# Fusing the sender-side score and value projections of the edge phase into one matmul, with a new PSUM layout, semaphores and evacuation

A Trainium2 kernel in raw Bass, reviewed for correctness before it was run.

## The reference

~~~python
import numpy as np
import jax
import jax.numpy as jnp
def _softmax(x, axis=-1):
    return jax.nn.softmax(x, axis=axis)
def _gelu(x):
    return jax.nn.gelu(x, approximate=True)
def _silu(x):
    return jax.nn.silu(x)
def _sigmoid(x):
    return jax.nn.sigmoid(x)
def _layernorm(x, axis=-1, eps=1e-05):
    m = jnp.mean(x, axis=axis, keepdims=True)
    v = jnp.var(x, axis=axis, keepdims=True)
    return (x - m) / jnp.sqrt(v + eps)
def _scatter_add(tgt, idx, src, axis=0):
    return tgt.at[idx].add(src)
def _segment_sum(src, seg, n):
    return jax.ops.segment_sum(src, seg, n)
kernel_name = 'mk_gnn_resnorm_d1_gnn_r64_372df4'
def setup_inputs(seed: int=0):
    np.random.seed(seed)
    _w = jnp.asarray
    def _rec_inputs():
        import jax
        import jax.numpy as jnp
        _gk = jax.random.key(seed)
        x = -0.000202 + 1 * jax.random.normal(jax.random.fold_in(_gk, 1), (100000, 128), jnp.float32)
        src = jax.random.randint(jax.random.fold_in(_gk, 2), (25000,), 0, 100000, jnp.int32)
        dst = jax.random.randint(jax.random.fold_in(_gk, 3), (25000,), 0, 100000, jnp.int32)
        _o = jnp.argsort(dst, stable=True)
        src = src[_o]
        dst = dst[_o]
        edge_attr_3 = 0.00011001 + 1.00018 * jax.random.normal(jax.random.fold_in(_gk, 11), (25000, 3), jnp.float32)
        edge_weight1 = jax.random.uniform(jax.random.fold_in(_gk, 13), (25000, 1), jnp.float32, 0.0, 1)
        node_vec = jax.random.uniform(jax.random.fold_in(_gk, 14), (100000,), jnp.float32, 0.0, 0.999973)
        return (x, src, dst, edge_attr_3, edge_weight1, node_vec)
    x, src, dst, edge_attr_3, edge_weight1, node_vec = _rec_inputs()
    def _L0_gnn_setup():
        import jax, jax.numpy as jnp
        import numpy as np
        N_NODES = 50000
        N_EDGES = 25000
        HIDDEN = 128
        SPATIAL = 3
        SCORE_HIDDEN = 128
        EPS = 1e-12
        key = jax.random.key(seed)
        ks = jax.random.split(key, 12)
        s = 0.02
        return {'h': jax.random.normal(ks[0], (N_NODES, HIDDEN), dtype=jnp.float32), 'edge_index': jax.random.randint(ks[1], (2, N_EDGES), 0, N_NODES, dtype=jnp.int64), 'rel_pos': jax.random.normal(ks[2], (N_EDGES, SPATIAL), dtype=jnp.float32), 'distance': jax.random.uniform(ks[3], (N_EDGES, 1), dtype=jnp.float32), 'node_weight': jax.random.uniform(ks[4], (N_NODES,), dtype=jnp.float32), 'W1': jax.random.normal(ks[5], (2 * HIDDEN + SPATIAL + 1, SCORE_HIDDEN), dtype=jnp.float32) * s, 'b1': jnp.zeros((SCORE_HIDDEN,), dtype=jnp.float32), 'W2': jax.random.normal(ks[6], (SCORE_HIDDEN, SCORE_HIDDEN), dtype=jnp.float32) * s, 'b2': jnp.zeros((SCORE_HIDDEN,), dtype=jnp.float32), 'W3': jax.random.normal(ks[7], (SCORE_HIDDEN, 1), dtype=jnp.float32) * s, 'b3': jnp.zeros((1,), dtype=jnp.float32), 'Wv': jax.random.normal(ks[8], (HIDDEN, HIDDEN), dtype=jnp.float32) * s}
    _L0_gnn_all = _L0_gnn_setup()
    _L0_gnn_in = {k: v for k, v in _L0_gnn_all.items() if k in ('W1', 'b1', 'W2', 'b2', 'W3', 'b3', 'Wv')}
    del _L0_gnn_all
    return {'x': x, 'src': src, 'dst': dst, 'edge_attr_3': edge_attr_3, 'edge_weight1': edge_weight1, 'node_vec': node_vec, 'L0_gnn_W1': _L0_gnn_in['W1'], 'L0_gnn_b1': _L0_gnn_in['b1'], 'L0_gnn_W2': _L0_gnn_in['W2'], 'L0_gnn_b2': _L0_gnn_in['b2'], 'L0_gnn_W3': _L0_gnn_in['W3'], 'L0_gnn_b3': _L0_gnn_in['b3'], 'L0_gnn_Wv': _L0_gnn_in['Wv']}
def reference(x, src, dst, edge_attr_3, edge_weight1, node_vec, L0_gnn_W1, L0_gnn_b1, L0_gnn_W2, L0_gnn_b2, L0_gnn_W3, L0_gnn_b3, L0_gnn_Wv):
    import jax
    import jax.numpy as jnp
    def _L0_gnn_ref(h, edge_index, rel_pos, distance, node_weight, W1, b1, W2, b2, W3, b3, Wv):
        import jax, jax.numpy as jnp
        import numpy as np
        N_NODES = 50000
        N_EDGES = 25000
        HIDDEN = 128
        SPATIAL = 3
        SCORE_HIDDEN = 128
        EPS = 1e-12
        num_nodes = h.shape[0]
        dst, src = (edge_index[0], edge_index[1])
        edge_feat = jnp.concatenate([h[dst], h[src], rel_pos, distance], axis=-1)
        x = jax.nn.silu(edge_feat @ W1 + b1)
        x = jax.nn.silu(x @ W2 + b2)
        scores = (x @ W3 + b3)[:, 0]
        mx = jax.ops.segment_max(scores, dst, num_segments=num_nodes)
        exp_scores = jnp.exp(scores - mx[dst])
        den = jax.ops.segment_sum(exp_scores, dst, num_segments=num_nodes)
        alpha = exp_scores / (den[dst] + EPS)
        msg = h[src] @ Wv * (alpha * node_weight[src])[:, None]
        out = jax.ops.segment_sum(msg, dst, num_segments=num_nodes)
        return h + out
    edge_index = jnp.stack([src, dst])
    x = _layernorm(x + _L0_gnn_ref(x, edge_index, edge_attr_3, edge_weight1, node_vec, L0_gnn_W1, L0_gnn_b1, L0_gnn_W2, L0_gnn_b2, L0_gnn_W3, L0_gnn_b3, L0_gnn_Wv), axis=-1)
    return x
_drawn_inputs = setup_inputs
def setup_inputs(seed=0):
    import zlib
    import numpy as np
    out = dict(_drawn_inputs(seed))
    spreads = {'L0_gnn_b1': (0.0, 2.0), 'L0_gnn_b2': (0.0, 2.0)}
    factors = {'edge_attr_3': 25.245,
     'edge_weight1': 64.0,
     'node_vec': 3.821,
     'L0_gnn_W1': 8.0,
     'L0_gnn_W2': 22.713,
     'L0_gnn_W3': 8.0}
    for name, (base, spread) in spreads.items():
        noise = np.random.default_rng([zlib.crc32(name.encode()), seed]).standard_normal(out[name].shape)
        drawn = base * np.exp(spread * noise) if base else spread * noise
        out[name] = jnp.asarray(drawn.astype(out[name].dtype))
    for name, factor in factors.items():
        out[name] = (out[name] * factor).astype(out[name].dtype)
    return out
~~~

## The kernel before

This version passed the check below.

Parts that the change does not touch are left out, as marked.

~~~python
from contextlib import ExitStack
import concourse.bass as bass
from concourse import mybir
F32 = mybir.dt.float32
BF16 = mybir.dt.bfloat16
I32 = mybir.dt.int32
ALU = mybir.AluOpType
ACT = mybir.ActivationFunctionType
P = 128
N = 100000
E = 25000
H = 128
TPG = 4
GE = TPG * P
G = -(-E // GE)
EP = G * GE
T = G * TPG
XW = H + 1
RW = 2 * H
BR = 16
BN = P * BR
NB = -(-N // BN)
LASTROW = N - BN
HS_RING, EF_RING, REC_RING, R_RING, X_RING = 6, 4, 3, 12, 4
HK_SEMS, SC_SEMS, Y_SEMS, FAR_RING = 16, 8, 4, 4
ACT_ROWS = 13
BATCH = 4
BT = BATCH * TPG
NBATCH = -(-G // BATCH)
Z_LAG, M_LAG = 9, 8
LAST_STEP = 64
SORTW = 256
SROWS = EP // SORTW
PADV = 3.0e38
HALFN, POSB, NEGB = 50000, 37200, 62799
IDBITS = 15
SORT_STEPS = "s" * 91 + "f" + "s" * 6 + "f" + "s" * 8 + "f" + "s" * 7 + "f" + "s" * 8 + "ffsfs"
SORT_FIRST, SORT_EACH = 8, 3
STEPS = 13
EPS_LN = 1e-5
EPS_DEN = 1e-12
FAR = -1.0e38
SKIP = float(1 << 20)
MAGIC = float(0x5F3759DF)
FLAT = (T + BT) * P
assert SROWS * SORTW == EP and T <= SORTW and EP < 1 << IDBITS and SROWS < P
assert (HALFN - POSB) >> 8 > 0 and NEGB < 255 << 8 and N - POSB < 255 << 8 and (NEGB - HALFN + 1) >> 8 > 0
def sort_plan():
    plan, flips, at = [], [], 0
    while at < len(SORT_STEPS):
# ... lines 51 to 57 left out
        at += n
    return plan, flips
SORT_PLAN, FLIP_TURNS = sort_plan()
TABLE_TURN = len(SORT_PLAN)
HK_FROM = TABLE_TURN + 1
LEAD = 8
B0 = G + 1
assert TABLE_TURN + 1 < G and len(FLIP_TURNS) == 7
def dense_plan():
    first = [1 + 3 * j for j in range(16)]
    return first + [B0 + (k * 9) // 8 for k in range(NB - len(first))]
DSTEP = dense_plan()
SC_FROM = DSTEP[-1] - B0 + 5
def pool_plan():
    order = []
    for g in range(G):
        order.append(("hs", g))
        if g >= HK_FROM:
            order.append(("hk", g - HK_FROM))
# ... lines 77 to 80 left out
    while r < G or sc < G:
# ... lines 82 to 87 left out
        elif sc < G and r >= min(SC_FROM, G):
            order.append(("sc", sc))
            sc += 1
    return order
def group_tiles(b):
    return min(BT, T - b * BT)
def gnn_kernel(nc, x, xw, snd_nat, rcv_nat, id_nat, signs, iota, ef_flat, w1, b1, w2, b2, w3, b3, wv, eye, out):
    rec_d = nc.dram_tensor("rec_d", (EP, RW), F32).ap()
    ef_d = nc.dram_tensor("ef_d", (36, EP), BF16).ap()
    far_d = nc.dram_tensor("far_d", (1, FLAT + P), BF16).ap()
    cont_d = nc.dram_tensor("cont_d", (1, FLAT + P), BF16).ap()
    fixi_d = nc.dram_tensor("fixi_d", (1, T), F32).ap()
    fara_d = nc.dram_tensor("fara_d", (1, T), F32).ap()
    part_d = nc.dram_tensor("part_d", (4, NBATCH * BT), F32).ap()
    yf_d = nc.dram_tensor("yf_d", (T, H), F32).ap()
    yl_d = nc.dram_tensor("yl_d", (T, H), F32).ap()
    with ExitStack() as ctx:
        def sb(name, shape, dt=F32):
            return ctx.enter_context(nc.sbuf_tensor(name, shape, dt))
        def sem(name):
            return ctx.enter_context(nc.semaphore(name))
        ident = sb("ident", [P, P])
        ident16 = sb("ident16", [P, P], BF16)
        w1a = sb("w1a", [P, H])
        w1b = sb("w1b", [P, H])
        w2s = sb("w2s", [P, H])
        wvh = sb("wvh", [P, H])
        wz = sb("wz", [P, 2 * BT - 1])
        w36 = sb("w36", [36, H], BF16)
        bcol = sb("bcol", [P, 3])
        snd_t = sb("snd_t", [P, T], I32)
        id_t = sb("id_t", [P, T], I32)
        kg_t = sb("kg_t", [P, T], I32)
        sidx_t = sb("sidx_t", [P, T], I32)
        kcol = sb("kcol", [P, T])
        kcol16 = sb("kcol16", [P, T], BF16)
        fixi = sb("fixi", [P, 2], I32)
        hk = sb("hk", [P, G, TPG, H])
        region = sb("region", [P, R_RING * TPG * RW])
        xin = sb("xin", [P, X_RING, BR, H])
        hkT = sb("hkT", [P, 2, GE])
        x1 = sb("x1", [P, GE])
# ... lines 130 to 144 left out
        def part(size):
            at[0] += size
            return region[:, at[0] - size:at[0]]
        hs = part(HS_RING * TPG * XW).rearrange("p (r q w) -> p r q w", r=HS_RING, q=TPG)
        hsT = part(2 * GE).rearrange("p (r e) -> p r e", r=2)
        rec = part(REC_RING * TPG * RW).rearrange("p (r q w) -> p r q w", r=REC_RING, q=TPG)
        ef = part(EF_RING * GE // 2).bitcast(BF16).rearrange("p (r e) -> p r e", r=EF_RING)
        sort_a = part(SORTW)
        sort_b = part(SORTW)
# ... lines 154 to 157 left out
        edge = part(32)
        assert at[0] <= R_RING * TPG * RW, at[0]
        hflat = hk[:].rearrange("p g q h -> p (g q h)")
        taken = [0]
        def early(size):
            taken[0] += size
            return hflat[:, taken[0] - size:taken[0]]
        efc = early(4 * T)
        efr = early(4 * T)
# ... lines 167 to 181 left out
        def late(size):
            used[0] += size
            return xflat[:, used[0] - size:used[0]]
        fm = late(4 * T).rearrange("p (k t) -> p k t", k=4)
        fara = late(T)
        cm = late(T + 1)
        cd = late(T + 1)
        cy = late(T + 1)
        fe = late(4 * T).rearrange("p (k t) -> p k t", k=4)
        fv = late(T)
        fw = late(T)
        yfix = late(2 * H).rearrange("p (k h) -> p k h", k=2)
        yrow = late(4 * H).rearrange("p (k h) -> p k h", k=4)
        fixf = late(2)
        bank = [ctx.enter_context(nc.psum_tensor(f"bank{n}", [P, GE], F32)) for n in range(8)]
        S = {n: sem(n) for n in (
            "snd_in", "t_in", "w_in", "wz_in", "wp_ready", "w36_in", "efp_ready", "efp_out", "setup", "consts",
            "T_ready", "hsT_ready", "A_ready", "M_ready", "recA", "recM",
            "flip_ready", "flip_done", "tab_ready", "rows_ready", "rows_out", "fix_in",
            "hkT_done", "hkT_ready", "mm1_done", "x1_ready", "mm2_done", "x2_ready", "score_done", "s_taken",
            "d_ready", "p_ready", "alpha_ready", "alphaT_done", "acol_ready", "krow_ready", "m_ready", "z_ready", "y_done",
            "y_stats", "chain_e", "res_ready", "dstats", "chain_d", "norm_a", "norm_d", "dense_written",
            "parts_ready", "parts_out", "fix_ready", "fixT_done", "fexp_ready", "fexp_done", "fixY_ready", "fixY_done",
            "fix_stats", "chain_f", "fix_res", "fix_out")}
        hs_in = [sem(f"hs_in{r}") for r in range(HS_RING)]
        ef_in = [sem(f"ef_in{r}") for r in range(EF_RING)]
        rec_out = [sem(f"rec_out{r}") for r in range(REC_RING)]
        r_in = [sem(f"r_in{r}") for r in range(R_RING)]
        hk_in = [sem(f"hk_in{r}") for r in range(HK_SEMS)]
        far_in = [sem(f"far_in{r}") for r in range(FAR_RING)]
        x_in = [sem(f"x_in{r}") for r in range(X_RING)]
        stored = [sem(f"stored{r}") for r in range(X_RING)]
        y_out = [sem(f"y_out{r}") for r in range(Y_SEMS)]
        scattered = [sem(f"scattered{r}") for r in range(SC_SEMS)]
        block = ctx.enter_context(nc.Block())
        def wait(eng, s, n):
            if n > 0:
                eng.wait_ge(S[s], n)
        def wait_ring(eng, ring, i, per):
            if i >= 0:
                eng.wait_ge(ring[i % len(ring)], (i // len(ring) + 1) * per)
        def blocks(u):
            return [j for j in range(NB) if DSTEP[j] == u]
        def rows_of(j):
            first = min(j * BN, LASTROW)
            return slice(first, first + BN)
        def batch_of(g):
            return g // BATCH
        def batch_end(b):
            return min(b * BATCH + BATCH, G) - 1
        def chain_turn(b):
            return batch_end(b) + Z_LAG + 1
        def res_turn(g):
            return max(chain_turn(batch_of(g)) + 1 + g % BATCH, g + Z_LAG + BATCH + 1)
        @block.sync
        def _(sp):
            sp.dma_start(snd_t[:], snd_nat).then_inc(S["snd_in"], 16)
            for to, frm in ((efc, ef_flat), (rcv_t, rcv_nat), (idrel, id_nat), (sgn, signs),
                            (lane, iota.to_broadcast((P, SORTW))), (wc[0:4], w1[2 * H:, :])):
                sp.dma_start(to, frm).then_inc(S["t_in"], 16)
            for to, frm in ((ident[:], eye), (w1a[:], w1[0:H, :]), (w1b[:], w1[H:2 * H, :]), (w2s[:], w2),
                            (wvh[:], wv), (bcol[:, 0:1], b1.rearrange("o h -> h o")),
                            (bcol[:, 1:2], b2.rearrange("o h -> h o")), (bcol[:, 2:3], b3.rearrange("o h -> h o"))):
                sp.dma_start(to, frm).then_inc(S["w_in"], 16)
            sp.wait_ge(S["consts"], 1)
            sp.dma_start(wz[:, BT - 1:BT], w3).then_inc(S["wz_in"], 16)
            def load_block(j):
                wait_ring(sp, stored, j - X_RING, 16)
                sp.dma_start(xin[:, j % X_RING], x[rows_of(j), :].rearrange("(p r) h -> p r h", p=P)
                             ).then_inc(x_in[j % X_RING], 16)
            def store_block(j):
                wait(sp, "norm_a", j + 1)
                wait(sp, "norm_d", j + 1)
                if j == NB - 1:
                    wait_ring(sp, stored, j - 1, 16)
                sp.dma_start(out[rows_of(j), :].rearrange("(p r) h -> p r h", p=P), xin[:, j % X_RING]
                             ).then_inc(stored[j % X_RING], 16)
            def dense(u):
                for j in blocks(u - 2):
                    store_block(j)
                for j in blocks(u + 2):
                    load_block(j)
            def load_ef(g):
                wait(sp, "A_ready", g - EF_RING + 1)
                sp.dma_start(ef[0:36, g % EF_RING, :], ef_d[:, g * GE:(g + 1) * GE]).then_inc(ef_in[g % EF_RING], 16)
            for j in blocks(1):
                load_block(j)
            sp.wait_ge(S["wp_ready"], 1)
            for i in range(3):
                for k in range(3):
                    sp.dma_start(w36[12 * i + 4 * k:12 * i + 4 * k + 4, :], wp[0:4, k, :]).then_inc(S["w36_in"], 16)
            sp.wait_ge(S["efp_ready"], 1)
            for i in range(3):
                for k in range(3):
                    sp.dma_start(ef_d[12 * i + 4 * k:12 * i + 4 * k + 4, :].rearrange("f (q e) -> (f q) e", q=32),
                                 efp[:, i, :]).then_inc(S["efp_out"], 16)
            sp.wait_ge(S["efp_out"], 144)
            for g in range(2):
                load_ef(g)
            def write_rec(j):
                wait(sp, "recA", j + 1)
                wait(sp, "recM", j + 1)
                sp.dma_start(rec_d[j * GE:(j + 1) * GE, :].rearrange("(q p) w -> p q w", p=P), rec[:, j % REC_RING]
                             ).then_inc(rec_out[j % REC_RING], 16)
            def sorted_rows():
                sp.wait_ge(S["rows_ready"], 1)
# ... lines 288 to 316 left out
            for s in range(LAST_STEP):
# ... lines 318 to 322 left out
                if B0 + s == DSTEP[-1] + 3:
                    for r in range(X_RING):
                        sp.wait_ge(stored[r], 16 * len(range(r, NB, X_RING)))
                    sp.sem_inc(S["dense_written"], 1)
            sp.dma_start(fara, fara_d.to_broadcast((P, T))).then_inc(S["fix_in"], 16)
            for k, (first, n) in enumerate(((0, P), (P, T - P))):
                sp.dma_start(fixf[0:n, k:k + 1], fixi_d[0:1, first:first + n].rearrange("o t -> t o")).then_inc(S["fix_in"], 16)
            sp.wait_ge(S["parts_ready"], 1)
            for k in range(4):
                sp.dma_start(part_d[k:k + 1, :].rearrange("o (b i) -> i (o b)", i=BT), part4[:, :, k],
                             allow_slow_non_contiguous=True).then_inc(S["parts_out"], 16)
            sp.wait_ge(S["parts_out"], 64)
            for k in range(4):
                sp.dma_start(fm[:, k, :], part_d[k:k + 1, 0:T].to_broadcast((P, T))).then_inc(S["fix_in"], 16)
            for r in range(Y_SEMS):
                sp.wait_ge(y_out[r], 32 * len(range(r, G, Y_SEMS)))
# ... lines 339 to 342 left out
        def _(pool):
            def gather(to, frm, index, done):
                pool.indirect_dma_start(out=to, out_offset=None, in_=frm,
                                        in_offset=bass.IndirectOffsetOnAxis(ap=index, axis=0)).then_inc(done, 16)
            def scatter(frm, index, done):
                pool.indirect_dma_start(out=out, out_offset=bass.IndirectOffsetOnAxis(ap=index, axis=0),
                                        in_=frm, in_offset=None, bounds_check=N - 1, oob_is_err=False).then_inc(done, 16)
            pool.wait_ge(S["snd_in"], 16)
            for kind, g in pool_plan():
                if kind == "hs":
                    wait(pool, "recM", g - HS_RING + 1)
                    for q in range(TPG):
                        t = g * TPG + q
                        gather(hs[:, g % HS_RING, q, :], xw, snd_t[:, t:t + 1], hs_in[g % HS_RING])
                elif kind == "hk":
                    if g == 0:
# ... lines 359 to 365 left out
                elif kind == "r":
                    if g == 0:
                        for r in range(REC_RING):
                            pool.wait_ge(rec_out[r], 16 * len(range(r, G, REC_RING)))
                        pool.wait_ge(S["rows_out"], 64)
                    wait(pool, "z_ready", g - R_RING + 1)
# ... lines 372 to 387 left out
            pool.wait_ge(S["fix_out"], 32)
        @block.scalar
        def _(act):
            def norm(u, lo, hi):
                for j in blocks(u - 1):
                    if lo == 0:
                        wait(act, "chain_d", (j + 1) * STEPS)
                    for n in range(lo, hi):
                        ins = nc.scalar.activation(xin[:, j % X_RING, n, :], xin[:, j % X_RING, n, :], ACT.Identity,
                                                   bias=drs[:, j % 2, 1, n:n + 1], scale=drs[:, j % 2, 0, n:n + 1])
                    if hi == ACT_ROWS:
                        ins.then_inc(S["norm_a"], 1)
            for i in range(B0):
                if i < G:
                    wait(act, "T_ready", i + 1)
                    wait(act, "M_ready", i - 1)
                    nc.scalar.activation(hsT[:, i % 2, :], bank[i % 2][:], ACT.Copy).then_inc(S["hsT_ready"], 1)
                norm(i, 0, 6)
                if i >= 1:
                    j = i - 1
                    wait(act, "A_ready", j + 1)
                    wait_ring(act, rec_out, j - REC_RING, 16)
                    nc.scalar.activation(rec[:, j % REC_RING, :, 0:H], bank[2 + j % 2][:].rearrange("p (q h) -> p q h", q=TPG),
                                         ACT.Copy).then_inc(S["recA"], 1)
                norm(i, 6, ACT_ROWS)
            for s in range(LAST_STEP):
                if s < G:
                    wait(act, "hkT_done", s + 1)
                    wait(act, "mm1_done", s - 1)
                    nc.scalar.activation(hkT[:, s % 2, :], bank[0][:], ACT.Copy).then_inc(S["hkT_ready"], 1)
                norm(B0 + s, 0, 4)
                if 0 <= s - 2 < G:
                    wait(act, "mm2_done", s - 1)
                    wait(act, "score_done", s - 2)
                    nc.scalar.activation(x2[:], bank[2][:], ACT.Silu, bias=bcol[:, 1:2]).then_inc(S["x2_ready"], 1)
                norm(B0 + s, 4, 8)
                if 0 <= s - 1 < G:
                    wait(act, "mm1_done", s)
                    wait(act, "mm2_done", s - 1)
                    nc.scalar.activation(x1[:], bank[1][:], ACT.Silu, bias=bcol[:, 0:1]).then_inc(S["x1_ready"], 1)
                for b in range(NBATCH):
                    if batch_end(b) + 4 == s:
                        n = group_tiles(b)
                        wait(act, "d_ready", b + 1)
                        nc.scalar.activation(soft[0:n, 3, :], soft[0:n, 2, :], ACT.Exp).then_inc(S["p_ready"], 1)
                norm(B0 + s, 8, ACT_ROWS)
                for g in range(G):
                    if res_turn(g) == s:
                        b = batch_of(g)
                        wait(act, "chain_e", (b + 1) * STEPS)
                        wait_ring(act, y_out, g, 32)
                        for q in range(TPG):
                            n = (g % BATCH) * TPG + q
                            ins = nc.scalar.activation(hk[:, g, q, :], hk[:, g, q, :], ACT.Identity,
                                                       scale=ers[:, b % 2, 0, n:n + 1], bias=ers[:, b % 2, 1, n:n + 1])
                        ins.then_inc(S["res_ready"], 1)
            act.wait_ge(S["fexp_ready"], 1)
            nc.scalar.activation(fe, fe, ACT.Exp).then_inc(S["fexp_done"], 1)
            act.wait_ge(S["chain_f"], STEPS)
            for k in range(2):
                ins = nc.scalar.activation(yfix[:, k, :], yfix[:, k, :], ACT.Identity,
# ... lines 449 to 451 left out
        def _(pe):
# ... lines 453 to 456 left out
            def flip(n):
                pe.wait_ge(S["flip_ready"], n + 1)
                if n < 4:
                    for h in range(2):
                        ins = pe.transpose(bank[6 + n % 2][:, h * P:(h + 1) * P], sort_b[:, h * P:(h + 1) * P], ident[:])
                elif n == 4:
                    pe.transpose(bank[6][0:1, 0:P], row["key"][:, 0:1], ident[:])
                    ins = pe.transpose(bank[6][0:1, P:2 * P], row["key"][:, SORTW - 1:SORTW], ident[:])
                elif n == 5:
                    pe.transpose(bank[7][:, 0:1], row["neg"][0:1, 0:P], ident[0:1, 0:1])
                    ins = pe.transpose(bank[7][:, 1:2], row["neg"][0:1, P:2 * P], ident[0:1, 0:1])
                else:
                    for k, name in enumerate(("id", "kg", "sidx", "seg")):
                        for h in range(2):
                            o = (k % 2) * T + h * SROWS
                            ins = pe.transpose(bank[6 + k // 2][:, o:o + SROWS], row[name][0:SROWS, h * P:(h + 1) * P],
                                               ident[0:SROWS, 0:SROWS])
                ins.then_inc(S["flip_done"], 1)
            for i in range(B0):
                if i < G:
                    wait_ring(pe, hs_in, i, 16 * TPG)
                    wait(pe, "hsT_ready", i - 1)
                    for q in range(TPG):
                        ins = pe.transpose(bank[i % 2][:, q * P:(q + 1) * P], hs[:, i % HS_RING, q, 0:H], ident[:])
                    ins.then_inc(S["T_ready"], 1)
                if i >= 1:
                    j = i - 1
                    wait(pe, "hsT_ready", j + 1)
                    wait_ring(pe, ef_in, j, 16)
                    wait(pe, "recA", j - 1)
                    for q in range(TPG):
                        to = bank[2 + j % 2][:, q * P:(q + 1) * P]
                        pe.matmul(to, hsT[:, j % 2, q * P:(q + 1) * P], w1b[:], start=True, stop=False)
                        ins = pe.matmul(to, ef[0:36, j % EF_RING, q * P:(q + 1) * P], w36[:], start=False, stop=True)
                    ins.then_inc(S["A_ready"], 1)
                    wait(pe, "recM", j - 1)
                    for q in range(TPG):
                        ins = pe.matmul(bank[4 + j % 2][:, q * P:(q + 1) * P], hsT[:, j % 2, q * P:(q + 1) * P], wvh[:],
                                        start=True, stop=True)
                    ins.then_inc(S["M_ready"], 1)
                for n, turn in enumerate(FLIP_TURNS):
                    if turn == i:
                        flip(n)
            pe.wait_ge(S["recA"], G)
            pe.wait_ge(S["recM"], G)
            pe.wait_ge(S["tab_ready"], 1)
            for s in range(LAST_STEP):
                if s < G:
                    wait_ring(pe, hk_in, s, 16 * TPG)
                    wait(pe, "hkT_ready", s)
                    for q in range(TPG):
                        ins = pe.transpose(bank[0][:, q * P:(q + 1) * P], hk[:, s, q, :], ident[:])
                    ins.then_inc(S["hkT_done"], 1)
                g = s - Z_LAG
                if 0 <= g < G:
                    wait(pe, "m_ready", g + 1)
                    wait(pe, "y_done", g - 1)
                    for q in range(TPG):
                        ins = pe.matmul(bank[5 + g % 2][:, q * P:(q + 1) * P], m_q[:, g % 2, q, :], rr[:, g % R_RING, q, H:RW],
                                        start=True, stop=True)
                    ins.then_inc(S["z_ready"], 1)
                g = s - 3
                if 0 <= g < G:
# ... lines 520 to 522 left out
                    for q in range(TPG):
                        n = (g % BATCH) * TPG + q
                        ins = pe.matmul(bank[3][0:BT, 0:P], wz[:, BT - 1 - n:2 * BT - 1 - n], x2[:, q * P:(q + 1) * P],
                                        start=(n == 0), stop=(last and q == TPG - 1), skip_group_check=True)
                    ins.then_inc(S["score_done"], 1)
                g = s - 2
                if 0 <= g < G:
                    wait(pe, "x1_ready", g + 1)
                    wait(pe, "x2_ready", g)
                    pe.matmul(bank[2][:], w2s[:], x1[:], start=True, stop=True).then_inc(S["mm2_done"], 1)
                g = s - 1
                if 0 <= g < G:
                    wait(pe, "hkT_ready", g + 1)
                    wait_ring(pe, r_in, g, 16 * TPG)
                    wait(pe, "x1_ready", g)
                    pe.matmul(bank[1][:], w1a[:], hkT[:, g % 2, :], start=True, stop=False, skip_group_check=True)
                    for q in range(TPG):
                        ins = pe.matmul(bank[1][:, q * P:(q + 1) * P], rr[:, g % R_RING, q, 0:H], ident[:], is_transpose=True,
                                        start=False, stop=(q == TPG - 1), skip_group_check=True)
                    ins.then_inc(S["mm1_done"], 1)
                for b in range(NBATCH):
                    if batch_end(b) + 5 == s:
                        n = group_tiles(b)
                        wait(pe, "alpha_ready", b + 1)
                        wait(pe, "acol_ready", b)
                        pe.transpose(bank[7][:, 0:n], soft[0:n, 5, :], ident[0:n, 0:n]).then_inc(S["alphaT_done"], 1)
                g = s - M_LAG
                if 0 <= g < G:
                    wait(pe, "m_ready", g)
                    for q in range(TPG):
                        t = g * TPG + q
                        ins = pe.matmul(bank[4][:, q * P:(q + 1) * P], kcol16[:, t:t + 1].to_broadcast((P, P)), ident16[:],
                                        start=True, stop=True)
                    ins.then_inc(S["krow_ready"], 1)
            pe.wait_ge(S["fix_in"], 16 * 11)
            for k in range(2):
                pe.transpose(bank[k][:, 0:P], yrow[:, 2 * k, :], ident[:])
                ins = pe.transpose(bank[k][:, P:T], yrow[0:T - P, 2 * k + 1, :], ident[0:T - P, 0:T - P])
            ins.then_inc(S["fixT_done"], 1)
            pe.wait_ge(S["fixY_ready"], 1)
            pe.transpose(bank[2][:, 0:P], fv[:, 0:P], ident[:])
            pe.transpose(bank[2][0:T - P, P:2 * P], fv[:, P:T], ident[:]).then_inc(S["fixY_done"], 1)
        @block.vector
        def _(dve):
# ... lines 567 to 575 left out
            vec.memset(cwd[:], 1.0)
            link(vec.memset(cwe[:], 1.0))
            dve.wait_ge(S["t_in"], 96)
            def split(src, rest, to):
                link(vec.tensor_copy(to[:, 0, :], src))
                link(vec.tensor_tensor(rest, src, to[:, 0, :], ALU.subtract))
                link(vec.tensor_copy(to[:, 1, :], rest))
                link(vec.tensor_tensor(rest, rest, to[:, 1, :], ALU.subtract))
                link(vec.tensor_copy(to[:, 2, :], rest))
            split(wc[0:4], wr[0:4], wp[0:4])
            dve.sem_inc(S["wp_ready"], 1)
            split(efc, efr, efp)
            dve.sem_inc(S["efp_ready"], 1)
            dve.wait_ge(S["w_in"], 128)
            vec.tensor_copy(ident16[:], ident[:])
            link(vec.tensor_scalar(wvh[:], wvh[:], 0.5, None, ALU.mult))
            dve.sem_inc(S["consts"], 1)
            def sort():
                vec.tensor_copy(id_i, idrel)
                vec.memset(sort_a, PADV)
                link(vec.tensor_copy(key_f, rcv_t))
                link(vec.tensor_scalar(neg_f, key_f, float(HALFN), None, ALU.is_lt))
                link(vec.tensor_scalar(sgn_f, neg_f, -2.0, 1.0, ALU.mult, ALU.add))
                link(vec.tensor_tensor(key_f, key_f, sgn_f, ALU.mult))
                link(vec.scalar_tensor_tensor(out=key_f, in0=neg_f, scalar=float(NEGB + POSB), in1=key_f, op0=ALU.mult, op1=ALU.add))
                link(vec.tensor_scalar(m_i, key_f, -float(POSB), None, ALU.add))
                link(vec.tensor_scalar(m_i, m_i, IDBITS, None, ALU.logical_shift_left))
                link(vec.tensor_tensor(m_i, m_i, id_i, ALU.bitwise_or))
                link(vec.tensor_tensor(sort_a[:, 0:T], m_i.bitcast(F32), sgn_f, ALU.mult))
                link(vec.tensor_scalar(sort_b, sort_a, sgn[:, 0:1], None, ALU.mult))
                def two(v, j):
                    w = v.rearrange("p (c two j) -> p c two j", two=2, j=j)
                    return w[:, :, 0, :], w[:, :, 1, :]
                def stage(frm, to, j):
                    (lo, hi), (tlo, thi) = two(frm, j), two(to, j)
                    vec.tensor_tensor(tlo, lo, hi, ALU.min)
                    link(vec.tensor_tensor(thi, lo, hi, ALU.max))
                def turned_stage(frm, to, k, j):
                    (lo, hi), (tlo, thi) = two(frm, j), two(to, j)
                    for w in (0, 1):
                        up, dn = (v.rearrange("p (m d n) j -> p m d n j", d=2, n=k // (2 * j)) for v in (lo, hi))
# ... lines 617 to 637 left out
                for m in range(1, 8):
                    link(vec.tensor_scalar(to, frm, sgn[:, m:m + 1], None, ALU.mult))
                    frm, to = to, frm
                    if m <= 5:
# ... lines 642 to 671 left out
                bits = frm.bitcast(I32)
                link(vec.tensor_scalar(row["neg"], frm, 0.0, None, ALU.is_lt))
                link(vec.tensor_scalar(row_i, bits, (1 << IDBITS) - 1, None, ALU.bitwise_and))
                link(vec.tensor_copy(row["id"], row_i))
                link(vec.tensor_scalar(row_i, bits, IDBITS, 0xFFFF, ALU.logical_shift_right, ALU.bitwise_and))
# ... lines 677 to 679 left out
                link(vec.scalar_tensor_tensor(out=row["key"], in0=row["neg"], scalar=float(NEGB - POSB), in1=row["key"],
                                              op0=ALU.mult, op1=ALU.add))
                link(vec.tensor_scalar(row["key"], row["key"], float(POSB), None, ALU.add))
                handed()
                yield
# ... lines 685 to 691 left out
                def tiles(v):
                    return v.rearrange("p (h e) -> p h e", h=2)
                dve.wait_ge(S["flip_done"], 6)
                vec.tensor_copy(nxt[:, 0:SORTW - 1], key[:, 1:SORTW])
# ... lines 696 to 701 left out
                vec.tensor_tensor(same, key, nxt, ALU.is_equal)
                vec.tensor_scalar(row["kg"], key, float(N - 1), None, ALU.min)
                link(vec.tensor_tensor(start[:, 1:SORTW], key[:, 1:SORTW], key[:, 0:SORTW - 1], ALU.not_equal))
                vec.memset(tiles(start)[:, :, 0], 1.0)
                for h in range(2):
                    ins = vec.tensor_scalar(tiles(row["sidx"])[:, h, :], tiles(key)[:, h, :], prev[:, h:h + 1], None, ALU.is_equal)
                link(ins)
                yield
# ... lines 710 to 712 left out
                for h in range(2):
                    vec.tensor_tensor_scan(tiles(row["seg"])[:, h, :], row["zero"][:, 0:P], tiles(row["pos"])[:, h, :], 0.0,
                                           ALU.add, ALU.max)
                vec.tensor_scalar(far16, start, FAR, None, ALU.mult)
                vec.tensor_scalar(cont16, start, -1.0, 1.0, ALU.mult, ALU.add)
                came, whole, ends = edge[:, 6:8], edge[:, 8:10], edge[:, 10:12]
# ... lines 719 to 737 left out
            def chain(stats, n, s, o, w, step_sem, base, gate):
# ... lines 739 to 749 left out
                after(1)
                step(vec.tensor_scalar(ai, vi, 1, None, ALU.logical_shift_right)); yield
                after(2)
                gate()
# ... lines 754 to 788 left out
                        more()
                    ins.then_inc(S["norm_d"], 1)
            network = sort()
            for i in range(B0):
                steps = SORT_PLAN[i] if i < len(SORT_PLAN) else 0
                dense_norm(i)
                dense_stats(i)
                for n in range(steps):
                    if n == 1:
                        more(4)
                    next(network, None)
                    more(2)
                more(6)
                if i >= 1:
                    j = i - 1
                    wait(dve, "M_ready", j + 1)
                    wait_ring(dve, rec_out, j - REC_RING, 16)
                    w = hs[:, j % HS_RING, :, H:H + 1].to_broadcast((P, TPG, H))
                    vec.tensor_tensor(rec[:, j % REC_RING, :, H:RW], bank[4 + j % 2][:].rearrange("p (q h) -> p q h", q=TPG), w,
                                      ALU.mult).then_inc(S["recM"], 1)
                more(99)
            def softmax_first(b):
                n, r = group_tiles(b), b % FAR_RING
                sc, mf, d = soft[0:n, 0, :], soft[0:n, 1, :], soft[0:n, 2, :]
                wait(dve, "score_done", batch_end(b) + 1)
                wait(dve, "alphaT_done", b)
                vec.tensor_scalar(sc, bank[3][0:n, 0:P], bcol[0:n, 2:3], None, ALU.add).then_inc(S["s_taken"], 1)
                more()
                wait_ring(dve, far_in, b, 32)
                dve.wait_ge(S["s_taken"], b + 1)
                link(vec.tensor_tensor_scan(mf, far[0:n, r, 0:P], sc, 0.0, ALU.add, ALU.max))
                link(vec.tensor_tensor_scan(soft[0:n, 4, :][:, ::-1], far[0:n, r, 1:P + 1][:, ::-1], mf[:, ::-1], 0.0, ALU.add, ALU.max))
                vec.tensor_tensor(d, sc, soft[0:n, 4, :], ALU.subtract).then_inc(S["d_ready"], 1)
                vec.tensor_copy(part4[0:n, b, 0:2], soft[0:n, 4, 0:P:P - 1])
            def softmax_second(b):
# ... lines 824 to 827 left out
                link(vec.tensor_tensor_scan(den[:, ::-1], far[0:n, r, 1:P + 1][:, ::-1], df[:, ::-1], 0.0, ALU.add, ALU.max))
                link(vec.tensor_scalar(den, den, EPS_DEN, None, ALU.add))
                vec.tensor_copy(part4[0:n, b, 2:4], den[:, 0:P:P - 1])
                link(vec.reciprocal(df, den))
# ... lines 832 to 919 left out
            dve.wait_ge(S["res_ready"], G)
            for _ in chain(("fix_stats", 1), 2, est[:, 1], ers[:, 1], cwe, "chain_f", 0, lambda: None):
                pass
def kernel(x, src, dst, edge_attr_3, edge_weight1, node_vec, L0_gnn_W1, L0_gnn_b1, L0_gnn_W2, L0_gnn_b2, L0_gnn_W3,
# ... lines 924 to 933 left out
    snd[:E] = dst
    ef = np.zeros((4, EP), np.float32)
    ef[0:3, :E] = np.asarray(edge_attr_3).T
    ef[3, :E] = np.asarray(edge_weight1)[:, 0]
    def nat(a):
        return np.ascontiguousarray(a.reshape(T, P).T)
    def row_signs():
        s = [np.where((np.arange(P) >> m) & 1, -1.0, 1.0) for m in range(7)] + [np.ones(P)]
        return np.stack([s[0]] + [s[m - 1] * s[m] for m in range(1, 8)], 1).astype(np.float32)
    arrays = {
        "x": np.asarray(x),
        "xw": np.concatenate([np.asarray(x), np.asarray(node_vec)[:, None]], axis=1),
        "snd_nat": nat(snd),
        "rcv_nat": nat(rcv),
        "id_nat": nat(np.arange(EP, dtype=np.float32)),
        "signs": row_signs(),
        "iota": (np.arange(SORTW, dtype=np.float32) % P).reshape(1, SORTW),
        "ef_flat": ef.reshape(P, 4 * EP // P),
        "w1": np.asarray(L0_gnn_W1),
        "b1": np.asarray(L0_gnn_b1).reshape(1, H),
        "w2": np.asarray(L0_gnn_W2),
# ... lines 955 to 962 left out
    for name, a in arrays.items():
        a = np.ascontiguousarray(a)
        feed[f"in_{name}"] = a
        args.append(nc.dram_tensor(f"in_{name}", a.shape, mb.dt.from_np(a.dtype), kind="ExternalInput").ap())
    out = nc.dram_tensor("out_rows", (N, H), mb.dt.float32, kind="ExternalOutput").ap()
# ... lines 968 to 971 left out
~~~

## The change

The score projection `w1b` and the halved value projection `wvh` share the stationary operand `hsT`, so they are placed side by side in one 256-column operand, `wsv`. One matmul per tile then replaces two and removes a weight load. Each PSUM bank now holds two tiles of [score | value]. A single semaphore, `AM_ready`, counts half groups, so ScalarE and VectorE can begin evacuating after two tiles instead of four.

~~~diff
--- before.py
+++ after.py
@@ -108,11 +108,10 @@
             return ctx.enter_context(nc.semaphore(name))
         ident = sb("ident", [P, P])
         ident16 = sb("ident16", [P, P], BF16)
         w1a = sb("w1a", [P, H])
-        w1b = sb("w1b", [P, H])
+        wsv = sb("wsv", [P, RW])
         w2s = sb("w2s", [P, H])
-        wvh = sb("wvh", [P, H])
         wz = sb("wz", [P, 2 * BT - 1])
         w36 = sb("w36", [36, H], BF16)
         bcol = sb("bcol", [P, 3])
         snd_t = sb("snd_t", [P, T], I32)
@@ -195,9 +194,9 @@
         fixf = late(2)
         bank = [ctx.enter_context(nc.psum_tensor(f"bank{n}", [P, GE], F32)) for n in range(8)]
         S = {n: sem(n) for n in (
             "snd_in", "t_in", "w_in", "wz_in", "wp_ready", "w36_in", "efp_ready", "efp_out", "setup", "consts",
-            "T_ready", "hsT_ready", "A_ready", "M_ready", "recA", "recM",
+            "T_ready", "hsT_ready", "AM_ready", "recA", "recM",
             "flip_ready", "flip_done", "tab_ready", "rows_ready", "rows_out", "fix_in",
             "hkT_done", "hkT_ready", "mm1_done", "x1_ready", "mm2_done", "x2_ready", "score_done", "s_taken",
             "d_ready", "p_ready", "alpha_ready", "alphaT_done", "acol_ready", "krow_ready", "m_ready", "z_ready", "y_done",
             "y_stats", "chain_e", "res_ready", "dstats", "chain_d", "norm_a", "norm_d", "dense_written",
@@ -219,8 +218,10 @@
                 eng.wait_ge(S[s], n)
         def wait_ring(eng, ring, i, per):
             if i >= 0:
                 eng.wait_ge(ring[i % len(ring)], (i // len(ring) + 1) * per)
+        def pair(j, q):
+            return bank[2 + 2 * (j % 2) + q // 2][:].rearrange("p (two w) -> p two w", two=2)
         def blocks(u):
             return [j for j in range(NB) if DSTEP[j] == u]
         def rows_of(j):
             first = min(j * BN, LASTROW)
@@ -238,10 +239,10 @@
             sp.dma_start(snd_t[:], snd_nat).then_inc(S["snd_in"], 16)
             for to, frm in ((efc, ef_flat), (rcv_t, rcv_nat), (idrel, id_nat), (sgn, signs),
                             (lane, iota.to_broadcast((P, SORTW))), (wc[0:4], w1[2 * H:, :])):
                 sp.dma_start(to, frm).then_inc(S["t_in"], 16)
-            for to, frm in ((ident[:], eye), (w1a[:], w1[0:H, :]), (w1b[:], w1[H:2 * H, :]), (w2s[:], w2),
-                            (wvh[:], wv), (bcol[:, 0:1], b1.rearrange("o h -> h o")),
+            for to, frm in ((ident[:], eye), (w1a[:], w1[0:H, :]), (wsv[:, 0:H], w1[H:2 * H, :]), (w2s[:], w2),
+                            (wsv[:, H:RW], wv), (bcol[:, 0:1], b1.rearrange("o h -> h o")),
                             (bcol[:, 1:2], b2.rearrange("o h -> h o")), (bcol[:, 2:3], b3.rearrange("o h -> h o"))):
                 sp.dma_start(to, frm).then_inc(S["w_in"], 16)
             sp.wait_ge(S["consts"], 1)
             sp.dma_start(wz[:, BT - 1:BT], w3).then_inc(S["wz_in"], 16)
@@ -261,9 +262,9 @@
                     store_block(j)
                 for j in blocks(u + 2):
                     load_block(j)
             def load_ef(g):
-                wait(sp, "A_ready", g - EF_RING + 1)
+                wait(sp, "AM_ready", 2 * (g - EF_RING + 1))
                 sp.dma_start(ef[0:36, g % EF_RING, :], ef_d[:, g * GE:(g + 1) * GE]).then_inc(ef_in[g % EF_RING], 16)
             for j in blocks(1):
                 load_block(j)
             sp.wait_ge(S["wp_ready"], 1)
@@ -399,17 +400,18 @@
                         ins.then_inc(S["norm_a"], 1)
             for i in range(B0):
                 if i < G:
                     wait(act, "T_ready", i + 1)
-                    wait(act, "M_ready", i - 1)
+                    wait(act, "AM_ready", 2 * (i - 1))
                     nc.scalar.activation(hsT[:, i % 2, :], bank[i % 2][:], ACT.Copy).then_inc(S["hsT_ready"], 1)
                 norm(i, 0, 6)
                 if i >= 1:
                     j = i - 1
-                    wait(act, "A_ready", j + 1)
                     wait_ring(act, rec_out, j - REC_RING, 16)
-                    nc.scalar.activation(rec[:, j % REC_RING, :, 0:H], bank[2 + j % 2][:].rearrange("p (q h) -> p q h", q=TPG),
-                                         ACT.Copy).then_inc(S["recA"], 1)
+                    for q in range(0, TPG, 2):
+                        wait(act, "AM_ready", 2 * j + q // 2 + 1)
+                        ins = nc.scalar.activation(rec[:, j % REC_RING, q:q + 2, 0:H], pair(j, q)[:, :, 0:H], ACT.Copy)
+                    ins.then_inc(S["recA"], 1)
                 norm(i, 6, ACT_ROWS)
             for s in range(LAST_STEP):
                 if s < G:
                     wait(act, "hkT_done", s + 1)
@@ -483,18 +485,16 @@
                     j = i - 1
                     wait(pe, "hsT_ready", j + 1)
                     wait_ring(pe, ef_in, j, 16)
                     wait(pe, "recA", j - 1)
-                    for q in range(TPG):
-                        to = bank[2 + j % 2][:, q * P:(q + 1) * P]
-                        pe.matmul(to, hsT[:, j % 2, q * P:(q + 1) * P], w1b[:], start=True, stop=False)
-                        ins = pe.matmul(to, ef[0:36, j % EF_RING, q * P:(q + 1) * P], w36[:], start=False, stop=True)
-                    ins.then_inc(S["A_ready"], 1)
                     wait(pe, "recM", j - 1)
                     for q in range(TPG):
-                        ins = pe.matmul(bank[4 + j % 2][:, q * P:(q + 1) * P], hsT[:, j % 2, q * P:(q + 1) * P], wvh[:],
-                                        start=True, stop=True)
-                    ins.then_inc(S["M_ready"], 1)
+                        to = bank[2 + 2 * (j % 2) + q // 2][:, (q % 2) * RW:(q % 2) * RW + RW]
+                        pe.matmul(to, hsT[:, j % 2, q * P:(q + 1) * P], wsv[:], start=True, stop=False, skip_group_check=True)
+                        ins = pe.matmul(to[:, 0:H], ef[0:36, j % EF_RING, q * P:(q + 1) * P], w36[:], start=False, stop=True,
+                                        skip_group_check=True)
+                        if q % 2:
+                            ins.then_inc(S["AM_ready"], 1)
                 for n, turn in enumerate(FLIP_TURNS):
                     if turn == i:
                         flip(n)
             pe.wait_ge(S["recA"], G)
@@ -587,9 +587,9 @@
             split(efc, efr, efp)
             dve.sem_inc(S["efp_ready"], 1)
             dve.wait_ge(S["w_in"], 128)
             vec.tensor_copy(ident16[:], ident[:])
-            link(vec.tensor_scalar(wvh[:], wvh[:], 0.5, None, ALU.mult))
+            link(vec.tensor_scalar(wsv[:, H:RW], wsv[:, H:RW], 0.5, None, ALU.mult))
             dve.sem_inc(S["consts"], 1)
             def sort():
                 vec.tensor_copy(id_i, idrel)
                 vec.memset(sort_a, PADV)
@@ -800,13 +800,14 @@
                     more(2)
                 more(6)
                 if i >= 1:
                     j = i - 1
-                    wait(dve, "M_ready", j + 1)
                     wait_ring(dve, rec_out, j - REC_RING, 16)
-                    w = hs[:, j % HS_RING, :, H:H + 1].to_broadcast((P, TPG, H))
-                    vec.tensor_tensor(rec[:, j % REC_RING, :, H:RW], bank[4 + j % 2][:].rearrange("p (q h) -> p q h", q=TPG), w,
-                                      ALU.mult).then_inc(S["recM"], 1)
+                    for q in range(0, TPG, 2):
+                        wait(dve, "AM_ready", 2 * j + q // 2 + 1)
+                        w = hs[:, j % HS_RING, q:q + 2, H:H + 1].to_broadcast((P, 2, H))
+                        ins = vec.tensor_tensor(rec[:, j % REC_RING, q:q + 2, H:RW], pair(j, q)[:, :, H:RW], w, ALU.mult)
+                    ins.then_inc(S["recM"], 1)
                 more(99)
             def softmax_first(b):
                 n, r = group_tiles(b), b % FAR_RING
                 sc, mf, d = soft[0:n, 0, :], soft[0:n, 1, :], soft[0:n, 2, :]
~~~

## The check

The check is the build for the chip, then a run in the instruction-level simulator with its race detector on. The run must end, and the outputs must be finite and agree with the reference within bounds. The ways it can end:

A. it passes
B. a data race: two accesses to the same memory (SBUF, PSUM or DRAM) that nothing orders, a PSUM bank conflict among them
C. a semaphore race: a wait that different increments can meet, or an increment or clear that is not ordered with a wait and can change what the wait sees
D. deadlock or hang: instructions wait on each other for ever, whether the build finds the cycle, the simulator stops, or the run times out
E. NaN or inf turns up in an output or on the way
F. wrong values: finite, but they differ from the reference by more than the check allows
G. a read of memory that was never written or still holds another tile's data, or an access out of bounds
H. the build refuses the kernel: no space, an operand or instruction that the hardware rules do not allow, or a check of the builder such as low-precision accumulation
I. the chip stops the program with an error

## The review, before the run

**PSUM banks 2 to 5, ScalarE against VectorE (riskiest).** Before, the score product went to `bank[2 + j % 2]`, read only by ScalarE. The value product went to `bank[4 + j % 2]`, read only by VectorE. Now `pair(j, q)` is `bank[2 + 2 * (j % 2) + q // 2]`, and each bank holds columns A0 | M0 | A1 | M1, each 128 wide.

- ScalarE reads `pair(j, q)[:, :, 0:H]` and VectorE reads `pair(j, q)[:, :, H:RW]`. These are the same 2 KiB bank and the same 128 partitions.
- Both wait on the same value, `2 * j + q // 2 + 1`, so one PE increment releases both. For j = 0, q = 0 both start on bank 2 at `AM_ready` 1.
- ScalarE signals `recA` and VectorE signals `recM`. PE and the later DMA work use them, but neither engine waits for the other within a trip. `rec_out` orders only group j-3.
- The bytes are disjoint. The Trainium skill's PSUM page says that any two of the three engines on one bank and quadrant at once collide, read against read and disjoint columns included.
- VectorE has variable sort work before its read, and that delay is not an ordering. A happens-before check at bank granularity sees an unordered pair on every trip; a timing-based check has G = 49 trips in which to meet an overlap.
- The shown parts of the old kernel give no counterexample, since each bank there has one evacuating engine at a time.

**PE against the readers.** PE waits for `recA` and `recM` at j-1, so groups up to j-2 are evacuated before their two banks are rewritten. While the first bank is drained, PE writes the second. Safe.

**Written bits.** For each q, `start=True` writes 256 columns, then the 36-row matmul adds onto `to[:, 0:H]`. The second q's `start=True` clears the bank's bits only after the first q's accumulation has finished, and the data stay. The value columns never get a `stop=True`, but `skip_group_check=True` is set. `bank[1]` already used an equally partial stop.

**Semaphore counts.** `AM_ready` rises at q = 1 and q = 3, so by 2 per group and 98 in all.
- `load_ef` waits 2(g-3), the end of group g-4, which held that slot.
- The `hsT` copy waits 2(i-1), the end of group i-2, the slot's last reader.
- Evacuation waits 2j+1, then 2j+2. All are right, and only PE increments.

**Deadlock.** The score matmul now also waits for `recM` of earlier groups. PE already needed that value before the value matmul in the same turn, ahead of any flip. PE's waits for `recA` and `recM` still point to an earlier turn, so no cycle appears.

**Completion of split evacuations.** Only the second instruction of each pair increments `recA` or `recM`. Queues are in order, and `norm` already puts its increment on the last activation only.

**Weights.** The two DMAs into `wsv` fill disjoint halves, and `w_in` still totals 8 × 16 = 128. VectorE halves `wsv[:, H:RW]` before `consts`. The old `wvh` matmul needed the same order, so PE's omitted prologue must supply it.

**Shapes, build and numerics.** 256 fp32 columns at offset 0 or 256 stay within one bank. The broadcast `(P, 2, H)` matches the sliced output and input. VectorE has one PSUM tensor input. Dot products and their order are unchanged. No unwritten column is read.

**Phase change.** PE waits for `recA` and `recM` at G before banks 2 to 5 change role.

The least trusted place is the pair of evacuation loops sharing each `pair(j, q)` bank. The remaining doubt is whether the detector counts two reads as a bank conflict.

A 0.29, B 0.62, C 0.01, D 0.02, E 0.01, F 0.02, G 0.01, H 0.01, I 0.01

Forecast: B

## The result

The version failed with a data race.

~~~text
PsumBankConflict: PSUM bank conflict (core 0): DVE READ(bank2) and the earlier Activation READ(bank2) both use PSUM bank 2, partitions 0-31, and nothing orders them: the earlier instruction is Activation instruction #3 and engine DVE is only synchronized with Activation instructions through #1. Two engines may not access one 2048-byte PSUM bank within the same 32-partition quadrant at the same time, reads included and whether or not their bytes overlap (here partitions 0-127 on Activation and 0-127 on DVE): the bank is one single-ported RAM per partition and the hardware does not arbitrate. On trn2 the NEFF runs to completion and NRT reports TRAINIUM_NC_ERROR_TYPE_PSUM_COLLISION (NRT_EXEC_COMPLETED_WITH_ERR, code 1004), a colliding read can return corrupted data and a colliding Activation or DVE write is mostly dropped; measured for every pairing of a PE write, an Activation read or write and a DVE read or write in one block, clean across quadrants and across banks. Order the two with a semaphore wait, or put them on different banks. (neuron-cc's scheduler fences such pairs, in a pass concourse does not run; Tile serializes the accesses to each PSUM bank.)
Prior Instruction I-3421 : ACT Activation wait:S[AM_ready]>=1 out=[dt.float32@region_set+4120:[[12288, 128], [256, 2], [1, 128]]] in=[dt.float32@bank2_set:[[512, 128], [256, 2], [1, 128]], 0, 1, 0] func=ActivationFunctionType.Copy 
Current Instruction I-8039 : DVE TensorTensor wait:S[AM_ready]>=1 out=[dt.float32@region_set+4248:[[12288, 128], [256, 2], [1, 128]]] in=[dt.float32@bank2_set+128:[[512, 128], [256, 2], [1, 128]], dt.float32@region_set+128:[[12288, 128], [129, 2], [0, 128]]] op=AluOpType.mult 
~~~

## The repair

A later version passed the same check. Against the failing version:

~~~diff
--- before.py
+++ after.py
@@ -346,18 +346,19 @@
                 pool.indirect_dma_start(out=to, out_offset=None, in_=frm,
                                         in_offset=bass.IndirectOffsetOnAxis(ap=index, axis=0)).then_inc(done, 16)
             def scatter(frm, index, done):
                 pool.indirect_dma_start(out=out, out_offset=bass.IndirectOffsetOnAxis(ap=index, axis=0),
                                         in_=frm, in_offset=None, bounds_check=N - 1, oob_is_err=False).then_inc(done, 16)
             pool.wait_ge(S["snd_in"], 16)
             for kind, g in pool_plan():
                 if kind == "hs":
                     wait(pool, "recM", g - HS_RING + 1)
+                    wait(pool, "recA", g - HS_RING + 1)
                     for q in range(TPG):
                         t = g * TPG + q
                         gather(hs[:, g % HS_RING, q, :], xw, snd_t[:, t:t + 1], hs_in[g % HS_RING])
                 elif kind == "hk":
                     if g == 0:
                         pool.wait_ge(S["tab_ready"], 1)
                         pool.wait_ge(S["efp_out"], 144)
                         pool.wait_ge(S["w36_in"], 144)
                     wait_ring(pool, hk_in, g - HK_SEMS, 16 * TPG)
@@ -401,21 +402,23 @@
             for i in range(B0):
                 if i < G:
                     wait(act, "T_ready", i + 1)
                     wait(act, "AM_ready", 2 * (i - 1))
                     nc.scalar.activation(hsT[:, i % 2, :], bank[i % 2][:], ACT.Copy).then_inc(S["hsT_ready"], 1)
                 norm(i, 0, 6)
                 if i >= 1:
                     j = i - 1
                     wait_ring(act, rec_out, j - REC_RING, 16)
-                    for q in range(0, TPG, 2):
-                        wait(act, "AM_ready", 2 * j + q // 2 + 1)
-                        ins = nc.scalar.activation(rec[:, j % REC_RING, q:q + 2, 0:H], pair(j, q)[:, :, 0:H], ACT.Copy)
+                    wait(act, "AM_ready", 2 * j + 1)
+                    nc.scalar.activation(rec[:, j % REC_RING, 0:2, 0:H], pair(j, 0)[:, :, 0:H], ACT.Copy)
+                    for q in range(2):
+                        ins = nc.scalar.activation(rec[:, j % REC_RING, q, H:RW], pair(j, 0)[:, q, H:RW], ACT.Identity,
+                                                   scale=hs[:, j % HS_RING, q, H:H + 1])
                     ins.then_inc(S["recA"], 1)
                 norm(i, 6, ACT_ROWS)
             for s in range(LAST_STEP):
                 if s < G:
                     wait(act, "hkT_done", s + 1)
                     wait(act, "mm1_done", s - 1)
                     nc.scalar.activation(hkT[:, s % 2, :], bank[0][:], ACT.Copy).then_inc(S["hkT_ready"], 1)
                 norm(B0 + s, 0, 4)
                 if 0 <= s - 2 < G:
@@ -796,22 +799,22 @@
                 for n in range(steps):
                     if n == 1:
                         more(4)
                     next(network, None)
                     more(2)
                 more(6)
                 if i >= 1:
                     j = i - 1
                     wait_ring(dve, rec_out, j - REC_RING, 16)
-                    for q in range(0, TPG, 2):
-                        wait(dve, "AM_ready", 2 * j + q // 2 + 1)
-                        w = hs[:, j % HS_RING, q:q + 2, H:H + 1].to_broadcast((P, 2, H))
-                        ins = vec.tensor_tensor(rec[:, j % REC_RING, q:q + 2, H:RW], pair(j, q)[:, :, H:RW], w, ALU.mult)
+                    wait(dve, "AM_ready", 2 * j + 2)
+                    w = hs[:, j % HS_RING, 2:4, H:H + 1].to_broadcast((P, 2, H))
+                    vec.tensor_copy(rec[:, j % REC_RING, 2:4, 0:H], pair(j, 2)[:, :, 0:H])
+                    ins = vec.tensor_tensor(rec[:, j % REC_RING, 2:4, H:RW], pair(j, 2)[:, :, H:RW], w, ALU.mult)
                     ins.then_inc(S["recM"], 1)
                 more(99)
             def softmax_first(b):
                 n, r = group_tiles(b), b % FAR_RING
                 sc, mf, d = soft[0:n, 0, :], soft[0:n, 1, :], soft[0:n, 2, :]
                 wait(dve, "score_done", batch_end(b) + 1)
                 wait(dve, "alphaT_done", b)
                 vec.tensor_scalar(sc, bank[3][0:n, 0:P], bcol[0:n, 2:3], None, ALU.add).then_inc(S["s_taken"], 1)
                 more()
~~~

## Which parts matter

Each of these was run through the same check:

- only the part of the repair at lines 355 to 355 (from `for q in range(TPG):`) of the failing version: failed with a data race, as before
- only the part of the repair at lines 410 to 412 (from `for q in range(0, TPG, 2):`) of the failing version: failed with a data race, as before
- only the part of the repair at lines 805 to 808 (from `for q in range(0, TPG, 2):`) of the failing version: failed with a data race, as before
- the repair without its part at lines 355 to 355 (from `for q in range(TPG):`) of the failing version: failed with a data race ("RaceCondition: Single-core race (core 0) / WRITE(region) without proper synchronization with prior op READ(region) which is Activation instruction #4, but this WRITE is only synchronized with Activation instructions through #1. The current op is SDMA packets on SWDGE queue 0 (qPoolDynamic) engines 0,1,2,3,4,5,6,7,8,9,10,11,12,13,14,15 (#24 on engine 0). / Prior Instruction I-3422 : ACT Activation out=[dt.float32@region_set+4248:[[12288, 128], [1, 128]]] in=[dt.float32@bank2_set+128:[[512, 128], [1, 128]], 0, dt.float32@region_set+128:[[12288, 128], [1, 1")
- the repair without its part at lines 410 to 412 (from `for q in range(0, TPG, 2):`) of the failing version: failed with a data race, as before
- the repair without its part at lines 805 to 808 (from `for q in range(0, TPG, 2):`) of the failing version: failed with a data race, as before

## Why

The fault is the pair of evacuation loops over the new layout. `pair(j, q)` selects `bank[2 + 2 * (j % 2) + q // 2]`, and each such bank holds two tiles of score and value columns. ScalarE reads `pair(j, q)[:, :, 0:H]` and VectorE reads `pair(j, q)[:, :, H:RW]`, so both engines read the same bank on all 128 partitions. Each loop's only AM_ready wait is for `2 * j + q // 2 + 1`, so one PE increment releases both. Neither loop waits for the other engine's read of the bank.

The message matches the first evacuation, j = 0 and q = 0:

- ScalarE's first trip issues only the `hsT` copy, instruction #1. `norm` has no block yet, because `DSTEP` starts at 1 and `norm` looks at u - 1.
- Its second trip issues the next `hsT` copy, #2, and then the score evacuation, #3. That is I-3421, with `wait:S[AM_ready]>=1`, reading `bank2_set`.
- VectorE's I-8039 carries the same wait and reads `bank2_set+128`.
- PE waited for `hsT_ready` at 1 before the matmuls that raised `AM_ready`. VectorE therefore knows of ScalarE only through #1, as the message says. Nothing orders #3 with its read.

The bytes are disjoint, but the rule is per bank and quadrant, reads included. In the old layout ScalarE alone evacuated banks 2 and 3 in this phase, and VectorE alone banks 4 and 5. The fusion kept the split by column while the bank boundary moved to a split by tile.

The repair makes the split follow the bank again. ScalarE takes both halves of tiles 0 and 1 from `pair(j, 0)` and applies the node weight with `scale=hs[:, j % HS_RING, q, H:H + 1]`. VectorE takes both halves of tiles 2 and 3 from `pair(j, 2)`. Each bank has one evacuating engine, and PE still waits for `recA` and `recM` to reach j - 1 before reusing the banks of group j - 2. This cures the conflict instead of hiding it.

Neither half suffices alone, as the runs show. With only the ScalarE part, the unchanged VectorE loop still reads `pair(j, 0)`. With only the VectorE part, the unchanged ScalarE loop still reads `pair(j, 2)`. Both cases failed as before. Adding the Pool wait to only one half also failed as before.

The added `wait(pool, "recA", g - HS_RING + 1)` does not touch the bank conflict. By itself it left the failure as it was. It is needed because the repair gives ScalarE a new read of `hs`. Without it the check reported a gather writing `region` over Activation instruction #4, the scaled evacuation of tile 0 in group 0. In the failing version only VectorE's evacuation read that weight column, and `recM` covered it.

A repair that keeps the column split and makes one engine wait for the other at each bank was not run. The evidence does not show which later banks the check would have reported, since it stopped at the first conflict. The rest of the change, including `wsv`, the fused matmul and the `AM_ready` counts on PE and the loads, stands unaltered in the version that passed.

## On a chip

It would do harm on a chip whenever the two reads overlap in time, which one shared release makes possible but no run here timed. The Trainium skill's page "PSUM — Partial Sum Buffer" reports that overlapping ScalarE and VectorE reads of one bank and quadrant, disjoint columns included, raise `PSUM_COLLISION`. The run then ends with status 1004, and colliding reads mostly return wrong data.

## The review in hindsight

The review named the cause and chose the right letter. The deciding step was "Both wait on the same value, `2 * j + q // 2 + 1`, so one PE increment releases both. For j = 0, q = 0 both start on bank 2 at `AM_ready` 1." That is exactly the pair in the message. It also set aside the two false comforts, disjoint bytes and VectorE's variable sort delay, and saw that `recA` and `recM` are not waited on between the two engines within a trip.

It left 0.29 on passing, on the doubt "whether the detector counts two reads as a bank conflict". The page it relied on already includes reads, and the message confirms that the check does too.

One buffer went without a line: the `hs` ring, whose reuse rests on `recM`. It was safe in this version, and it is where the repair needed a further wait.

## What to carry to other kernels

When a fusion packs products with different consumers into one PSUM bank, list for each bank and quadrant every engine that reads or writes it, and require that the accesses of any two are ordered. Disjoint columns and read-only access do not help, and two waits on the same producer increment order neither consumer after the other. Dividing the evacuation by bank removed the conflict here. When that moves an operand's read to another engine, extend the wait that guards the operand's buffer, as the gather into `hs` needed `recA`.
